# A change to a kernel

A Trainium2 kernel in Tile. Each change is traced through the code before it is run; then its result is given, and at the end why.

## The inputs

The reference program's inputs, by name, type and shape:

~~~text
x: float32 [1875, 256]
src: int32 [31875]
dst: int32 [31875]
edge_attr_32: float32 [31875, 32]
edge_type_8: int32 [31875]
edge_weight: float32 [31875]
L0_gnn_W1: float32 [4, 256, 256]
L0_gnn_b1: float32 [4, 256]
L0_gnn_W2: float32 [4, 256, 256]
L0_gnn_b2: float32 [4, 256]
L0_gnn_eW: float32 [4, 32, 256]
L0_gnn_eb: float32 [4, 256]
L0_gnn_eps: float32 [4]
L0_gnn_gamma: float32 [4, 256]
L0_gnn_beta: float32 [4, 256]
L0_ffn_attention_mask: float32 [8, 1, 1, 256]
L0_ffn_wr: float32 [256, 1]
L0_ffn_br: float32 [1]
L0_ffn_w1: float32 [256, 1024]
L0_ffn_b1: float32 [1024]
L0_ffn_w2: float32 [1024, 256]
L0_ffn_b2: float32 [256]
L1_gnn_W: float32 [8, 256, 256]
L1_gnn_attn_src: float32 [8, 32]
L1_gnn_attn_dst: float32 [8, 32]
L1_ffn_gate_w: float32 [256, 8]
L1_ffn_gate_b: float32 [8]
L1_ffn_w1: float32 [8, 256, 1024]
L1_ffn_b1: float32 [8, 1024]
L1_ffn_w2: float32 [8, 1024, 256]
L1_ffn_b2: float32 [8, 256]
L2_gnn_W1: float32 [256, 256]
L2_gnn_b1: float32 [256]
L2_gnn_W2: float32 [256, 256]
L2_gnn_b2: float32 [256]
L2_ffn_Wr: float32 [256, 8]
L2_ffn_br: float32 [8]
L2_ffn_ln_g: float32 [8, 256]
L2_ffn_ln_b: float32 [8, 256]
L2_ffn_W1: float32 [8, 256, 1024]
L2_ffn_b1: float32 [8, 1024]
L2_ffn_W2: float32 [8, 1024, 256]
L2_ffn_b2: float32 [8, 256]
L3_gnn_W: float32 [256, 256]
L3_gnn_b: float32 [256]
L3_ffn_gate_w: float32 [256, 16]
L3_ffn_gate_b: float32 [16]
L3_ffn_w1: float32 [16, 256, 512]
L3_ffn_b1: float32 [16, 512]
L3_ffn_w2: float32 [16, 512, 256]
L3_ffn_b2: float32 [16, 256]
L3_ffn_gamma: float32 [256]
L3_ffn_beta: float32 [256]
~~~

## The kernel

This version passes the check below. Parts that the changes do not touch are left out, as marked.

~~~python
from contextlib import ExitStack
import numpy as np
import concourse.bass as bass
import concourse.tile as tile
from concourse import mybir
from concourse._compat import with_exitstack
F32 = mybir.dt.float32
I32 = mybir.dt.int32
BF16 = mybir.dt.bfloat16
AF = mybir.ActivationFunctionType
ALU = mybir.AluOpType
AX = mybir.AxisListType
PSUM = bass.MemoryType.PSUM
DRAM = bass.MemoryType.DRAM
P = 128
N = 1875
NT = 15
NP = NT * P
# ... lines 19 to 21 left out
D = 256
KD = D // P
ED = 32
# ... lines 25 to 35 left out
WT = 18
WLAST = 12
WIN = [WT] * (NT - 1) + [WLAST]
WCOL = sum(WIN)
WG = 7
GN = 16
GT = 3
NG = NP // GN
GP = P // GN
GCOL = NG * GT
# ... lines 46 to 49 left out
def bcast(ap, n):
    return bass.AP(tensor=ap.tensor, offset=ap.offset, ap=[[0, P], [1, n]])
def by_tile(ap):
    return ap.rearrange("(t p) d -> p t d", p=P)
class Net:
    def __init__(self, ctx, tc, a, out):
        self.tc, self.nc, self.a, self.out = tc, tc.nc, a, out
        self.const = ctx.enter_context(tc.tile_pool(name="const", bufs=1))
        self.dram = ctx.enter_context(tc.tile_pool(name="dram", bufs=1, space=DRAM))
# ... lines 59 to 75 left out
        self.before = const.tile([P, P], F32, name="before")
        nc.vector.tensor_scalar(self.before, jp, 0.0, None, op0=ALU.is_lt)
# ... lines 78 to 112 left out
    def plan(self):
# ... lines 114 to 119 left out
        ) as ps:
# ... lines 121 to 126 left out
            rows = sb.tile([half, 2, 5, P], F32, name="rows")
            for h in range(2):
                for i0, n in ((2, 1), (0, 2), (3, 2)):
# ... lines 130 to 133 left out
                    nc.scalar.copy(rows[:, h, i0:i0 + n, :], t)
                nc.sync.dma_start(
                    self.lin.rearrange("i (h k p) -> h k i p", h=2, p=P)[h], rows[:, h])
# ... lines 137 to 141 left out
            long = sb.tile([P, ET - GT], F32, name="long")
            nc.vector.tensor_tensor(long, grp[:, GT:], grp[:, :ET - GT], ALU.is_equal)
# ... lines 144 to 149 left out
            nc.vector.tensor_tensor(fell, rows[:, :, 2, 0:P - 1], rows[:, :, 2, 1:P], ALU.is_gt)
# ... lines 151 to 160 left out
            nc.vector.tensor_scalar(n[:, NT - 1:NT], st[:, NT - 1:NT], -1.0,
                                    float(E + P * (WT - WLAST)), op0=ALU.mult, op1=ALU.add)
            most = sb.tile([1, 5], F32, name="most")
            nc.vector.tensor_reduce(most[:, 0:1], n, AX.X, ALU.max)
            nc.vector.tensor_scalar(most[:, 0:1], most[:, 0:1], float(P * WT), None, op0=ALU.is_le)
# ... lines 166 to 169 left out
            nc.vector.tensor_scalar(self.starts[:, 0:NT - 1], st[:, 0:NT - 1], float(EP - P * WT),
# ... lines 171 to 173 left out
    def windows(self):
        nc, tc, a = self.nc, self.tc, self.a
        one = self.wpool
# ... lines 177 to 188 left out
        ) as ps:
            first = sb.tile([P, NT, WT], F32, name="firstnode")
            nc.gpsimd.iota(first, pattern=[[P, NT], [0, WT]], base=0, channel_multiplier=0,
# ... lines 192 to 195 left out
            for t in range(NT):
                starts.append(nc.values_load(
                    self.starts[0:1, t:t + 1], engines=[mybir.EngineType.SP], min_val=0,
                    max_val=EP - P * WIN[t],
                    skip_runtime_bounds_check_because="counts of edges, held to the range"))
            for ts in groups:
                n = sum(WIN[t] for t in ts)
                c0 = ts[0] * WT
                w = sb.tile([n, 7, P], F32, name=f"rows{ts[0]}")
                for t in ts:
                    r = (t - ts[0]) * WT
                    nc.sync.dma_start(
                        w[r:r + WIN[t], 0:5, :],
                        self.lin[:, bass.ds(starts[t], P * WIN[t])].rearrange(
# ... lines 210 to 215 left out
                cs = slice(c0, c0 + n)
# ... lines 217 to 226 left out
    def group_rows(self, one, sb, ps):
# ... lines 228 to 232 left out
        for j in range(GP):
            lt = sb.tile([P, WCOL], F32, name="g_lt", bufs=2)
            nc.vector.tensor_scalar(lt, self.wdst, float(j * GN), None, op0=ALU.is_lt)
            n = (NT - 1) * WT
            nc.vector.tensor_reduce(less[:, :NT - 1, j:j + 1],
                                    lt[:, :n].rearrange("p (t j) -> p t j", j=WT), AX.X, ALU.add)
            nc.vector.tensor_reduce(less[:, NT - 1, j:j + 1], lt[:, n:], AX.X, ALU.add)
        pc = ps.tile([P, 2, GN * NT], F32, name="padj").rearrange("p i n -> p (i n)")[:, :NG]
        nc.tensor.matmul(pc, self.ones, less.rearrange("p t g -> p (t g)"), start=True, stop=True)
        at = sb.tile([1, NT, GP], F32, name="g_at")
        nc.vector.tensor_copy(at, self.starts[0:1, 0:NT, None].to_broadcast([1, NT, GP]))
        nc.vector.tensor_tensor(at, at, pc[0:1, :].rearrange("p (t g) -> p t g", g=GP), ALU.add)
        start = one.tile([1, NG], I32, name="g_start")
        nc.vector.tensor_scalar(start, at.rearrange("p t g -> p (t g)"), float(EP - GT * P), None,
                                op0=ALU.min)
        self.grows = []
        step = NG // 3
        n = step * GT
        for q in range(3):
            w = one.tile([n, 3, P], F32, name=f"g_rows{q}")
            for g in range(step):
                v = nc.values_load(start[0:1, q * step + g:q * step + g + 1],
                                   engines=[mybir.EngineType.SP], min_val=0, max_val=EP - GT * P,
                                   skip_runtime_bounds_check_because="counts of edges, held to the range")
                self.later(nc.sync.dma_start(
                    w[g * GT:(g + 1) * GT, :, :],
                    self.lin[0:5:2, bass.ds(v, GT * P)].rearrange("i (u p) -> u i p", p=P)))
            self.grows.append(w)
    def group_columns(self, q, sb, ps):
        nc = self.nc
        n = NG // 3 * GT
        w = self.grows[q]
        first = sb.tile([P, NG // 3, GT], F32, name="g_first")
        self.later(nc.gpsimd.iota(first, pattern=[[GN, NG // 3], [0, GT]], base=q * GN * (NG // 3),
                                  channel_multiplier=0, allow_small_or_imprecise_dtypes=True))
        cs = slice(q * n, (q + 1) * n)
        src = sb.tile([P, n], I32, name="g_src")
        high = sb.tile([P, n], I32, name="g_high")
        highf = sb.tile([P, n], F32, name="g_highf")
        for i in range(3):
            pt = ps.tile([P, 2, GN * NT], F32, name="padj").rearrange("p i n -> p (i n)")[:, :n]
            nc.tensor.transpose(pt, w[:, i, :], self.ident[:n, :n])
            if i == 0:
                nc.vector.tensor_copy(src, pt)
                nc.vector.tensor_scalar(high, src, P.bit_length() - 1, None,
                                        op0=ALU.logical_shift_right)
                nc.vector.tensor_copy(highf, high)
                nc.vector.scalar_tensor_tensor(self.grow[:, cs], highf, -float(P), pt,
                                               op0=ALU.mult, op1=ALU.add)
            elif i == 1:
                nc.vector.tensor_tensor(self.gcol[:, cs], pt, first.rearrange("p g u -> p (g u)"),
                                        ALU.subtract)
                nc.vector.scalar_tensor_tensor(self.gcol[:, cs], self.gcol[:, cs], float(NT),
                                               highf, op0=ALU.mult, op1=ALU.add)
            else:
                nc.vector.tensor_copy(self.gwt[:, cs], pt)
    def adjacency(self, pools):
        nc, pin = self.nc, self.later
        for pair in range(NG // 2):
            t, q = divmod(2 * pair, GP)
            if q == 0:
                self.adj_stage = pools["st"].tile([P, NT, P], F32, name="adj")
            pa = pools["ad"].tile([P, 2, GN * NT], F32, name="padj")
            for i in range(2):
                for u in range(GT):
                    c = (2 * pair + i) * GT + u
                    row = pools["r"].tile([P, P], F32, name="row")
                    pin(nc.vector.tensor_scalar(row, self.iota, self.grow[:, c:c + 1], None,
                                                op0=ALU.is_equal))
                    col = pools["c"].tile([P, GN * NT], F32, name="col")
                    pin(nc.vector.tensor_scalar(col, self.wide, self.gcol[:, c:c + 1],
                                                self.gwt[:, c:c + 1], op0=ALU.is_equal,
                                                op1=ALU.mult))
                    yield "rows"
                    pin(nc.tensor.matmul(pa[:, i, :], row, col, start=u == 0, stop=u == GT - 1))
                    if u < GT - 1 or i == 0:
                        yield "sum"
            pin(nc.scalar.copy(
                self.adj_stage[:, :, q * GN:(q + 2) * GN].rearrange("p a (i n) -> p i n a", i=2),
                pa.rearrange("p i (n a) -> p i n a", a=NT)))
            if q == GP - 2:
                nc.sync.dma_start(self.adj[t], self.adj_stage)
            yield "pair"
    def window_attrs(self, one, starts):
# ... lines 317 to 322 stand in the diff
            for i in range(4):
                rows = self.attr[i * ED:(i + 1) * ED, t]
                us = 2 if n >= 10 + 2 * i else 1
                if n >= 16:
                    nc.sync.dma_start(
                        rows.rearrange("d (u v) p -> d u (v p)", u=2),
                        v[:, :16 * P].rearrange("d (u i n) -> d i u n", u=2, i=4)[:, i])
                else:
                    for u in range(us):
                        o = (8 * u + 2 * i) * P
                        nc.sync.dma_start(rows[:, 2 * u:2 * u + 2].rearrange("d v p -> d (v p)"),
                                          v[:, o:o + 2 * P])
            if n > 16:
                i = t % 4
                nc.sync.dma_start(
                    self.tail[i * ED:(i + 1) * ED, t // 4].rearrange("d v p -> d (v p)"),
                    v[:, 16 * P:18 * P])
    def fast(self):
        with self.tc.tile_pool(name="win", bufs=1) as self.wpool:
            self.fast_layer0_gnn()
            self.layer0_ffn()
            self.fast_layer1_gnn()
            self.layer1_ffn()
            self.degrees()
            self.fast_layer2_gnn()
            self.layer2_ffn()
            self.fast_layer3_gnn()
            self.layer3_ffn()
        self.store()
    def slow(self):
        self.first_edges()
        self.prepare_experts()
        self.layer0_gnn()
        self.layer0_ffn()
        self.layer1_gnn()
        self.layer1_ffn()
        self.layer2_gnn()
        self.layer2_ffn()
        self.layer3_gnn()
        self.layer3_ffn()
        self.store()
    def store(self):
        full = N // P
        self.nc.sync.dma_start(by_tile(self.out[:full * P, :]), self.x[:, :full, :])
        self.nc.sync.dma_start(self.out[full * P:, :], self.x[:N - full * P, full, :])
    def member(self, out, c, weighted=False):
        nc = self.nc
        if weighted:
            nc.vector.tensor_scalar(out, self.iota, self.wdst[:, c:c + 1], self.wwt[:, c:c + 1],
                                    op0=ALU.is_equal, op1=ALU.mult)
        else:
            nc.vector.tensor_scalar(out, self.iota, self.wdst[:, c:c + 1], None, op0=ALU.is_equal)
    def norm_rows(self, out, x, sb):
        nc = self.nc
        st = sb.tile([P, 6], F32, name="n_st")
        mv = sb.tile([P, 2], F32, name="n_mv")
        nc.vector.bn_stats(st, x)
        nc.vector.bn_aggr(mv, st)
        ve = sb.tile([P, 1], F32, name="n_ve")
        nc.vector.tensor_scalar(ve, mv[:, 1:2], LN_EPS, None, op0=ALU.add)
        rs = sb.tile([P, 1], F32, name="n_rs")
        self.rsqrt(rs, ve, sb)
        nc.vector.tensor_scalar(out, x, mv[:, 0:1], rs, op0=ALU.subtract, op1=ALU.mult)
    def turned(self, out, x, ps, tag="mm"):
        nc = self.nc
        t = ps.tile([P, KD, P], F32, name=tag)
        for c in range(KD):
            nc.tensor.transpose(t[:, c, :], x[:, c * P:(c + 1) * P], self.ident)
        nc.scalar.copy(out, t)
    def fast_layer0_gnn(self):
        nc, tc, a = self.nc, self.tc, self.a
        with ExitStack() as ctx:
            one = ctx.enter_context(tc.tile_pool(name="q1", bufs=1))
            wp = ctx.enter_context(tc.tile_pool(name="qw", bufs=2))
            y = one.tile([P, NT, D], F32, name="y")
            self.adj = self.dram.tile([NT, P, NT, P], F32, name="adj")
            self.wide = one.tile([P, GN * NT], F32, name="wide")
            nc.gpsimd.iota(self.wide, pattern=[[1, GN * NT]], base=0, channel_multiplier=0,
                           allow_small_or_imprecise_dtypes=True)
            h = one.tile([P, NT, D], F32, name="hres")
            tables = [self.dram.tile([NP, D], F32, name=f"qt{l}") for l in range(4)]
            ebs = []
            for l in range(4):
                ebs.append(self.vector_row(one, a["L0_gnn_eb"][l], f"eb{l}"))
            with tc.tile_pool(name="qn", bufs=1) as sb:
                self.layernorm(y, self.x, sb)
                t0 = sb.tile([P, NT, D], F32, name="tab0")
                nc.vector.tensor_tensor(t0, y, ebs[0][:, None, :].to_broadcast([P, NT, D]),
                                        ALU.add)
                nc.sync.dma_start(by_tile(tables[0]), t0)
            starts = self.windows()
            w = self.gine_weights(0, wp)
            pools = {
                "g": ctx.enter_context(tc.tile_pool(name="qg", bufs=10)),
                "m": ctx.enter_context(tc.tile_pool(name="qm", bufs=4)),
                "s": ctx.enter_context(tc.tile_pool(name="qs", bufs=6)),
                "r": ctx.enter_context(tc.tile_pool(name="qr", bufs=4)),
                "e": ctx.enter_context(tc.tile_pool(name="qe", bufs=2)),
                "pe": ctx.enter_context(tc.tile_pool(name="qp", bufs=1, space=PSUM)),
                "pa": ctx.enter_context(tc.tile_pool(name="qa", bufs=2, space=PSUM)),
                "mm": ctx.enter_context(tc.tile_pool(name="qx", bufs=1, space=PSUM)),
                "ad": ctx.enter_context(tc.tile_pool(name="qd", bufs=1, space=PSUM)),
                "st": ctx.enter_context(tc.tile_pool(name="qt", bufs=1)),
                "c": ctx.enter_context(tc.tile_pool(name="qc", bufs=4)),
            }
            self.window_attrs(one, starts)
            with tc.tile_pool(name="gc", bufs=1) as sb:
                self.group_rows(one, sb, pools["ad"])
            pools["gc"] = ctx.enter_context(tc.tile_pool(name="gk", bufs=1))
            self.fast_gine(y, h, tables, ebs, w, wp, pools)
    def gine_weights(self, l, wp):
        nc, a = self.nc, self.a
        nxt = (l + 1) % 4
        w = {
            "w1": self.weight(wp, a["L0_gnn_W1"][l], "w1"),
            "w2": self.weight(wp, a["L0_gnn_W2"][l], "w2"),
            "b1": self.vector_col(wp, a["L0_gnn_b1"][l], D, "b1"),
            "b2": self.vector_row(wp, a["L0_gnn_b2"][l], "b2"),
            "eps": self.vector_row(wp, a["L0_gnn_eps"][l:l + 1], "eps", 1),
            "gam": self.vector_row(wp, a["L0_gnn_gamma"][nxt], "gam"),
# ... lines 443 to 451 stand in the diff
        nc, pin = self.nc, self.later
        AHEAD, GATHERS = 4, 8
        items = []
        for l in range(4):
            for t in range(NT):
                items += [(l, t, k) for k in range(WIN[t] // 2)]
        total = len(items)
        ws = {0: w}
        gs, pes, ms, ss, accs = {}, {}, {}, {}, {}
        def gather(q):
            l, t, k = items[q]
            gs[q] = pools["g"].tile([P, 2, D], F32, name="g")
            for v in range(2):
                c = t * WT + 2 * k + v
                self.gather(gs[q][:, v, :], tables[l], self.wsrc[:, c:c + 1])
# ... lines 467 to 477 stand in the diff
            c = t * WT + 2 * k
            ss[q] = pools["s"].tile([P, 2, P], F32, name="s")
            pin(nc.vector.tensor_tensor(
                ss[q], self.iota[:, None, :].to_broadcast([P, 2, P]),
                self.wdst[:, c:c + 2, None].to_broadcast([P, 2, P]), ALU.is_equal))
        def messages(q):
            l, t, k = items[q]
            g = gs.pop(q)
            m = pools["m"].tile([P, 2, D + 1 if l == 0 else D], F32, name="m")
            pin(nc.vector.tensor_tensor(g, g, pes.pop(q), ALU.add))
            pin(nc.scalar.activation(m[:, :, :D], g, AF.Relu))
            if l == 0:
                c = t * WT + 2 * k
                pin(nc.scalar.copy(m[:, :, D:], self.wwt[:, c:c + 2, None]))
            ms[q] = m
        def sums(q):
            l, t, k = items[q]
            if k == 0:
                accs[t] = pools["pa"].tile([P, D + 1 if l == 0 else D], F32, name="acc")
            m, s = ms.pop(q), ss.pop(q)
            end = k == WIN[t] // 2 - 1
            for v in range(2):
                pin(nc.tensor.matmul(accs[t], s[:, v, :], m[:, v, :], start=k == v == 0,
                                     stop=end and v == 1))
            return end
        adj = self.adjacency(pools)
        state = {"g": 0, "units": 0, "at": "pair"}
        def advance():
            state["at"] = next(adj, None)
            state["units"] += 1
        def gathers(to, layer):
            while state["g"] < min(to, total) and items[state["g"]][0] <= layer:
                gather(state["g"])
                state["g"] += 1
        gathers(GATHERS, 0)
        for q in range(AHEAD):
            edges(q)
        members(0)
        messages(0)
        node = None
        for q, (l, t, k) in enumerate(items):
            slot = l * NT + t
            if k == 0:
                if t == 2 and l < 3:
                    ws[l + 1] = self.gine_weights(l + 1, wp)
                if slot == NT + 3:
                    self.prepare_experts()
                if slot in (5, 10, 15):
                    while state["at"] != "pair":
                        advance()
                    self.group_columns(slot // 5 - 1, pools["gc"], pools["ad"])
# ... lines 529 to 568 stand in the diff
        for m in range(KD):
            for kc in range(KD):
                pin(nc.tensor.matmul(p1[:, m, :], w["w1"][:, kc, m * P:(m + 1) * P], zT[:, kc, :],
                                     start=kc == 0, stop=kc == KD - 1))
            pin(nc.scalar.activation(uT[:, m, :], p1[:, m, :], AF.Relu, bias=w["b1"][:, m:m + 1]))
        yield True
        p2 = ps.tile([P, KD, P], F32, name="mm")
        p2 = p2.rearrange("p c n -> p (c n)")
        for kc in range(KD):
            pin(nc.tensor.matmul(p2, uT[:, kc, :], w["w2"][:, kc, :], start=kc == 0,
                                 stop=kc == KD - 1))
        x = h[:, t, :]
        pin(nc.vector.tensor_tensor(x, skip if l else w["b2"], p2, ALU.add))
        st = sb.tile([P, 6], F32, name="n_st")
        mv = sb.tile([P, 2], F32, name="n_mv")
        pin(nc.vector.bn_stats(st, x))
        pin(nc.vector.bn_aggr(mv, st))
        ve = sb.tile([P, 1], F32, name="n_ve")
        pin(nc.vector.tensor_scalar(ve, mv[:, 1:2], LN_EPS, None, op0=ALU.add))
        sd = sb.tile([P, 1], F32, name="n_sd")
        pin(nc.scalar.activation(sd, ve, AF.Sqrt))
        yield True
        rs = sb.tile([P, 1], F32, name="n_rs")
        self.inverse(rs, ve, sd, sb)
        o = y[:, t, :]
        pin(nc.vector.scalar_tensor_tensor(o, x, mv[:, 0:1], w["gam"], op0=ALU.subtract,
# ... lines 595 to 600 stand in the diff
            row = sb.tile([P, D], F32, name="row")
            pin(nc.vector.tensor_tensor(row, o, ebs[l + 1], ALU.add))
            nc.sync.dma_start(tables[l + 1][t * P:(t + 1) * P, :], row)
    def fast_layer1_gnn(self):
        nc, tc, a = self.nc, self.tc, self.a
        width = D + H
        table = self.dram.tile([R * NP, width], F32, name="rq_h")
        with ExitStack() as ctx:
            keep = ctx.enter_context(tc.tile_pool(name="rq0", bufs=1))
            adst = keep.tile([P, NT, R, H], F32, name="adst")
            with ExitStack() as c2:
                one = c2.enter_context(tc.tile_pool(name="rq1", bufs=1))
                sb = c2.enter_context(tc.tile_pool(name="rq2", bufs=2))
                ps = c2.enter_context(tc.tile_pool(name="rqp", bufs=2, space=PSUM))
                att = one.tile([P, KD, 2 * H], F32, name="att")
                nc.vector.memset(att, 0.0)
                for i, n in enumerate(("L1_gnn_attn_src", "L1_gnn_attn_dst")):
                    for h in range(H):
                        q = (h % 4) * HD
                        nc.sync.dma_start(att[q:q + HD, h // 4, i * H + h:i * H + h + 1],
                                          a[n][h:h + 1, :].rearrange("o d -> d o"))
                xl = one.tile([P, NT, D], F32, name="xl")
                self.layernorm(xl, self.x, one)
                xT = one.tile([P, KD, NP], F32, name="xT")
                self.transposed(xT, xl, ps)
                for r in range(R):
                    w = self.weight(sb, a["L1_gnn_W"][r], "w")
                    wx = sb.tile([P, KD, D + 2 * H], F32, name="wx")
                    nc.sync.dma_start(wx[:, :, :D],
                                      a["L1_gnn_WT"][r].rearrange("(c p) m -> p c m", p=P))
                    for c in range(KD):
                        pa = ps.tile([P, 2 * H], F32, name="pa")
                        for kc in range(KD):
                            nc.tensor.matmul(pa, w[:, kc, c * P:(c + 1) * P], att[:, kc, :],
                                             start=kc == 0, stop=kc == KD - 1)
                        nc.vector.tensor_copy(wx[:, c, D:], pa)
                    hr = sb.tile([P, NT, width], F32, name="hr")
                    for t in range(NT):
                        p = ps.tile([P, D + 2 * H], F32, name="ph")
                        for kc in range(KD):
                            nc.tensor.matmul(p, xT[:, kc, t * P:(t + 1) * P], wx[:, kc, :],
                                             start=kc == 0, stop=kc == KD - 1)
                        nc.scalar.copy(hr[:, t, :], p[:, :width])
                        nc.vector.tensor_copy(adst[:, t, r, :], p[:, width:])
                    nc.sync.dma_start(by_tile(table[r * NP:(r + 1) * NP, :]), hr)
            with ExitStack() as c2:
                one = c2.enter_context(tc.tile_pool(name="rq3", bufs=1))
                hot = one.tile([P, WCOL, R], F32, name="typehot")
                nc.vector.tensor_tensor(
                    hot, self.iota[:, None, :R].to_broadcast([P, WCOL, R]),
                    self.wtype[:, :, None].to_broadcast([P, WCOL, R]), ALU.is_equal)
                ad3 = one.tile([P, 3, NT, R * H], BF16, name="ad3")
                with tc.tile_pool(name="rqr", bufs=1) as sb:
                    rest = sb.tile([P, 2, NT, R * H], F32, name="adrest")
                    self.in_three([ad3[:, i] for i in range(3)],
                                  adst.rearrange("p t r h -> p t (r h)"),
                                  [rest[:, i] for i in range(2)])
                pools = {
                    "g": c2.enter_context(tc.tile_pool(name="rqg", bufs=4)),
                    "k": c2.enter_context(tc.tile_pool(name="rqk", bufs=3)),
                    "s": c2.enter_context(tc.tile_pool(name="rqs", bufs=2)),
                    "o": c2.enter_context(tc.tile_pool(name="rqo", bufs=1)),
                    "b": c2.enter_context(tc.tile_pool(name="rqb", bufs=2)),
                    "pt": c2.enter_context(tc.tile_pool(name="rqt", bufs=2, space=PSUM)),
                    "pz": c2.enter_context(tc.tile_pool(name="rqz", bufs=2, space=PSUM)),
                    "pm": c2.enter_context(tc.tile_pool(name="rqm", bufs=1, space=PSUM)),
                    "pa": c2.enter_context(tc.tile_pool(name="rqa", bufs=2, space=PSUM)),
                }
                stage = {}
                for t in range(NT + 2):
                    if t < NT:
                        stage[t] = self.attention_edges(t, table, ad3, hot, pools)
                    if 0 <= t - 1 < NT:
                        self.attention_scores(stage[t - 1], pools)
                    if 0 <= t - 2 < NT:
                        self.attention_sums(stage.pop(t - 2), pools)
                    if 0 <= t - 1 < NT:
                        self.attention_weights(stage[t - 1], pools)
    def in_three(self, out, x, rest):
        nc = self.nc
# ... lines 681 to 685 left out
    def attention_edges(self, t, table, ad3, hot, pools):
        nc = self.nc
        n = WIN[t]
        c0 = t * WT
        sb = pools["b"]
# ... lines 691 to 696 left out
        row = pools["o"].tile([P, n * P], F32, name="dstrow")
        nc.sync.dma_start(row, self.lin[2:3, bass.ds(self.wstarts[t], n * P)].to_broadcast([P, n * P]))
# ... lines 699 to 728 left out
    def attention_scores(self, a, pools):
        nc = self.nc
        t, g, sc = a["t"], a["g"], a["sc"]
        n = WIN[t]
        c0 = t * WT
        sb, ps = pools["b"], pools["pt"]
# ... lines 735 to 755 left out
    def attention_weights(self, a, pools):
        nc = self.nc
        t, g, sc, s16, sT, fm3 = (a[k] for k in ("t", "g", "sc", "s16", "sT", "fm3"))
        n = WIN[t]
        sb = pools["b"]
# ... lines 761 to 787 left out
    def attention_sums(self, a, pools):
        nc = self.nc
        t, g, s = a["t"], a["g"], a["s"]
        n = WIN[t]
        sb = pools["b"]
# ... lines 793 to 839 left out
    def fast_layer2_gnn(self):
        nc, tc, a = self.nc, self.tc, self.a
        with tc.tile_pool(name="q2a", bufs=1) as ap, tc.tile_pool(name="q2", bufs=1) as one:
            ws = [self.gcn_weights(one, i, a[f"L2_gnn_W{i}"], a[f"L2_gnn_b{i}"]) for i in (1, 2)]
# ... lines 844 to 859 left out
            self.fast_gcn("d0", y, adj, ws[0], relu)
            self.fast_gcn("d1", y, adj, ws[1], softmax)
    def fast_layer3_gnn(self):
        nc, tc, a = self.nc, self.tc, self.a
        with tc.tile_pool(name="q3a", bufs=1) as ap, tc.tile_pool(name="q3", bufs=1) as one:
            ws = self.gcn_weights(one, 3, a["L3_gnn_W"], a["L3_gnn_b"])
# ... lines 866 to 874 left out
            self.fast_gcn("d2", xl, adj, ws, add)
# ... lines 876 to 900 left out
    def gather(self, out, table, at):
        self.nc.gpsimd.indirect_dma_start(
            out=out, out_offset=None, in_=table,
            in_offset=bass.IndirectOffsetOnAxis(ap=at, axis=0))
    def scatter(self, table, at, in_, add):
        kw = {"compute_op": ALU.add} if add else {}
        return self.nc.gpsimd.indirect_dma_start(
            out=table, out_offset=bass.IndirectOffsetOnAxis(ap=at, axis=0),
# ... lines 909 to 912 left out
    def apart(self, g, ins):
        self.tc.declare_no_dep(ins.ins, group=f"apart{g}",
                               reason="each row is written once in the group")
# ... lines 916 to 922 left out
    def behind(self, ins, first):
        self.tc.add_manual_dep(
            ins.ins, first.ins.name,
            mybir.DependencyInfo(mybir.DependencyClass.Sync, mybir.DependencyReason.DATA),
            reason="reads rows that the other wrote")
    def tables(self, name, width):
# ... lines 929 to 969 left out
    def transposed(self, out, x, ps, rows=NP):
        nc = self.nc
        for r0 in range(0, rows, CW):
            n = min(CW, rows - r0)
# ... lines 974 to 983 left out
    def vector_row(self, sb, ap, name, n=D):
# ... lines 985 to 996 left out
    def added_up(self, out, tabs, sb, width, first=None):
        nc = self.nc
        for c, t in enumerate(tabs):
            part = sb.tile([P, NT, width], F32, name="part")
            nc.sync.dma_start(part, by_tile(t[0:NP, :]))
            if c == 0 and first is None:
# ... lines 1003 to 1005 left out
    def gine(self, l, y, out, skip):
# ... lines 1007 to 1010 left out
        tabs = self.tables(f"gs{l}_", width)
        with ExitStack() as ctx:
# ... lines 1013 to 1017 left out
            ew = one.tile([ED + 1, D], F32, name="ew")
            nc.sync.dma_start(ew[0:ED, :], a["L0_gnn_eW"][l])
            nc.sync.dma_start(ew[ED:ED + 1, :], a["L0_gnn_eb"][l:l + 1, :])
            for k in range(ET):
                if k % EG == 0:
                    at = ea.tile([ED + 1, EG * P], F32, name="at")
                    nc.sync.dma_start(at[0:ED, :], a["edge_attr_32"][:, k * P:(k + EG) * P])
                    nc.vector.memset(at[ED:ED + 1, :], 1.0)
# ... lines 1026 to 1029 left out
                nc.tensor.matmul(pe, at[:, j * P:(j + 1) * P], ew, start=True, stop=True)
# ... lines 1031 to 1036 left out
        with ExitStack() as ctx:
# ... lines 1038 to 1043 left out
            b2 = self.vector_row(one, a["L0_gnn_b2"][l], "b2")
# ... lines 1045 to 1064 left out
            for t in range(NT):
# ... lines 1066 to 1069 left out
                nc.vector.tensor_tensor(out[:, t, :], b2 if skip is None else skip[:, t, :], p2,
                                        ALU.add)
            if skip is not None:
                nc.vector.tensor_tensor(out, out, b2[:, None, :].to_broadcast([P, NT, D]), ALU.add)
    def spread(self, k, m, width, tabs, sb, ps, weighted=False):
        nc = self.nc
        t = self.dst_row(k, ps)
        s = sb.tile([P, P], F32, name="same")
# ... lines 1078 to 1082 left out
        po = ps.tile([P, width], F32, name="sums")
# ... lines 1084 to 1107 left out
    def ffn_block(self, pools, xT, w1, w2, b1, fc, act, chunk, done):
        nc = self.nc
        sb, ps, po = pools
        cols = slice(chunk * CW, (chunk + 1) * CW)
# ... lines 1112 to 1152 left out
        at = sb.tile([P, NT], F32, name="fm_at")
# ... lines 1154 to 1171 left out
    def gates(self, out, hots, ws, sb, e):
        nc = self.nc
        shape = [P, NT, e]
        nc.vector.tensor_tensor(out, hots[0], ws[0][:, :, None].to_broadcast(shape), ALU.mult)
        nc.vector.tensor_tensor(hots[1], hots[1], ws[1][:, :, None].to_broadcast(shape), ALU.mult)
        nc.vector.tensor_tensor(out, out, hots[1], ALU.add)
    def layer0_ffn(self):
        nc, tc, a = self.nc, self.tc, self.a
        keep = N // 2 - 1
        with ExitStack() as ctx:
# ... lines 1182 to 1188 left out
            b2 = self.vector_row(one, a["L0_ffn_b2"], "b2")
# ... lines 1190 to 1199 left out
                row = sb.tile([P, NP], F32, name="row")
# ... lines 1201 to 1211 left out
                at = sb.tile([P, N], F32, name="at")
# ... lines 1213 to 1233 left out
            def done(t, p):
                y = pools[0].tile([P, D], F32, name="y")
                nc.vector.tensor_tensor(y, b2, p, ALU.add)
# ... lines 1237 to 1241 left out
    def layer1_ffn(self):
# ... lines 1243 to 1247 left out
        with ExitStack() as ctx:
# ... lines 1249 to 1298 left out
            wp = ctx.enter_context(tc.tile_pool(name="f1w", bufs=2))
            sb = ctx.enter_context(tc.tile_pool(name="f1h", bufs=2))
            ps = ctx.enter_context(tc.tile_pool(name="f1q", bufs=2, space=PSUM))
            for e in range(R):
                w1 = self.weight(wp, a["L1_ffn_w1"][e], "w1")
                w2 = self.weight(wp, a["L1_ffn_w2"][e], "w2")
                b1 = self.vector_col(wp, a["L1_ffn_b1"][e], 4 * D, "b1")
                b2 = self.vector_row(wp, a["L1_ffn_b2"][e], "b2")
# ... lines 1307 to 1322 left out
                for i in range(CH):
# ... lines 1324 to 1329 left out
                    nc.vector.tensor_tensor(ye[:n], p2[:n], b2[:n], ALU.add)
# ... lines 1331 to 1373 left out
    def small_columns(self, name, en, vectors, sb):
        nc, a = self.nc, self.a
        w = sum(n // P for _, n in vectors)
# ... lines 1377 to 1386 left out
    def assign(self, hots, en, sb, ps):
        nc = self.nc
        tiles = most_tiles(en)
        shape = [P, NT, en]
        both = sb.tile(shape, F32, name="both")
        nc.vector.tensor_tensor(both, hots[0], hots[1], ALU.add)
        nc.vector.tensor_tensor(both, both, self.valid[:, :, None].to_broadcast(shape), ALU.mult)
        flat = both.rearrange("p t e -> p (t e)")
        within = ps.tile(shape, F32, name="within")
        nc.tensor.matmul(within.rearrange("p t e -> p (t e)"), self.upto, flat, start=True, stop=True)
        total = ps.tile(shape, F32, name="total")
        nc.tensor.matmul(total.rearrange("p t e -> p (t e)"), self.ones, flat, start=True, stop=True)
        seen = sb.tile([P, NT + 1, en], F32, name="seen")
        nc.vector.memset(seen[:, 0, :], -1.0)
        for t in range(NT):
            nc.vector.tensor_tensor(seen[:, t + 1, :], seen[:, t, :], total[:, t, :], ALU.add)
# ... lines 1403 to 1425 left out
        at = sb.tile(shape, F32, name="at")
# ... lines 1427 to 1442 left out
    def dispatch(self, slots, at, ws, rows):
        nc = self.nc
        g = self.group()
        for i in range(2):
            nc.vector.tensor_copy(rows[:, :, i, D:D + 1], ws[i][:, :, None])
            nc.vector.tensor_scalar(rows[:, :, i, D + 1:], self.token[:, :, None], float(i * NP), None,
                                    op0=ALU.add)
        for t in range(NT):
            for i in range(2):
                self.apart(g, self.scatter(slots, at[i][:, t:t + 1], rows[:, t, i, :], False))
        return self.complete(g)
    def few_experts(self, pre, act, en, f, expert, filled, slots, outs, small, acc, w1n, w2n,
# ... lines 1455 to 1459 left out
        with ExitStack() as ctx:
            wp = ctx.enter_context(tc.tile_pool(name=f"{pre}w", bufs=2))
# ... lines 1462 to 1465 left out
            for k in range(most_tiles(en)):
                e = nc.values_load(expert[0:1, k:k + 1], engines=[mybir.EngineType.SP], min_val=0,
                                   max_val=en - 1,
                                   skip_runtime_bounds_check_because="held to the last expert")
                x = sb.tile([P, SH, D + 2], F32, name="xe")
                self.behind(nc.sync.dma_start(x, by_tile(slots[k * SL:(k + 1) * SL, :])), filled)
                w1 = wp.tile([P, KD, f], F32, name="w1")
                nc.sync.dma_start(w1, a[w1n][bass.ds(e, 1)].rearrange("o (c p) m -> p (o c) m", p=P))
                v = wp.tile([P, w], F32, name="cols")
                nc.sync.dma_start(v, small.rearrange("(e p) w -> e p w", p=P)[bass.ds(e, 1)]
                                  .rearrange("o p w -> p (o w)"))
                w2 = wp.tile([P, fc, D], F32, name="w2")
                nc.sync.dma_start(w2, a[w2n][bass.ds(e, 1)].rearrange("o (c p) m -> p (o c) m", p=P))
# ... lines 1479 to 1516 left out
    def gated_biases(self, acc, gate, en, b2n, sb, ps):
        nc = self.nc
        b2 = sb.tile([en, D], F32, name="b2")
        nc.sync.dma_start(b2, self.a[b2n])
        for t in range(NT):
# ... lines 1522 to 1526 left out
            nc.tensor.matmul(pb, gT, b2, start=True, stop=True)
# ... lines 1528 to 1536 left out
    def layer2_ffn(self):
        nc, tc, a = self.nc, self.tc, self.a
        with ExitStack() as ctx:
            one = ctx.enter_context(tc.tile_pool(name="f2", bufs=1))
            rows = one.tile([P, NT, 2, D + 2], F32, name="rows")
            ex = ExitStack()
            with ex:
# ... lines 1544 to 1563 left out
                self.layernorm(rows[:, :, 0, 0:D], xl, sb)
                nc.scalar.copy(rows[:, :, 1, 0:D], rows[:, :, 0, 0:D])
                filled = self.dispatch(self.room2[0], at, tops, rows)
# ... lines 1567 to 1571 left out
    def layer3_ffn(self):
        nc, tc, a = self.nc, self.tc, self.a
        en = 16
        with ExitStack() as ctx:
            one = ctx.enter_context(tc.tile_pool(name="f3", bufs=1))
            y = one.tile([P, NT, D], F32, name="y")
            rows = one.tile([P, NT, 2, D + 2], F32, name="rows")
            ex = ExitStack()
            with ex:
# ... lines 1581 to 1599 left out
                for i in range(2):
                    nc.scalar.copy(rows[:, :, i, 0:D], y)
                filled = self.dispatch(self.room3[0], at, [w0, ex_], rows)
# ... lines 1603 to 1613 left out
    def layer1_gnn(self):
# ... lines 1615 to 1617 left out
        at = self.dram.tile([R * NP, 2 * H], F32, name="rg_a")
        am = self.dram.tile([NP, H], F32, name="rg_m")
        maxs = self.tables("rg_mx", H)
        sums = self.tables("rg_s", width)
# ... lines 1622 to 1715 left out
        row = ps.tile([P, H, P], F32, name="srow")
# ... lines 1717 to 1740 left out
    def gcn(self, pre, x, w_ap, b_ap, out):
        nc, tc = self.nc, self.tc
        table = self.dram.tile([NP, D], F32, name=f"{pre}t")
        tabs = self.tables(f"{pre}s", D)
# ... lines 1745 to 1808 left out
def _laid_out(inputs):
# ... lines 1810 to 1813 left out
    a.pop("L0_ffn_attention_mask")
    more = EP - E
# ... lines 1816 to 1820 left out
    a["edge_attr_32"] = np.ascontiguousarray(np.pad(a["edge_attr_32"], ((0, more), (0, 0))).T)
# ... lines 1822 to 1838 left out
~~~

## The check

Each version is built for the chip and then run in the instruction-level simulator with its race detector on. The run must end, and the outputs must be finite and agree with the reference within bounds. A version can fail by a data race, a semaphore race, a deadlock, NaN or inf, wrong values, a read of memory that it has not written, or a refusal by the build. The simulator fills memory that was never written with NaN and refuses most reads of bytes that still belong to an earlier tile. Tile gives a tile its slot at its first write; tiles of one tag take their slots in the order in which the code first writes them, while other ready work may be reordered; a deadlock over slots is found when the kernel is built.

## Change 1, to the kernel above

~~~diff
--- before.py
+++ after.py
@@ -317,6 +317,8 @@
         nc = self.nc
         self.attr = one.tile([P, NT, 4, P], F32, name="w_attr")
         self.tail = one.tile([P, -(-NT // 4), 2, P], F32, name="w_tail")
+        nc.vector.memset(self.attr[:, NT - 1], 0.0)
+        nc.vector.memset(self.tail[:, NT // 4], 0.0)
         for t in range(NT):
             n = WIN[t]
             v = self.a["edge_attr_32"][:, bass.ds(starts[t], P * n)]
@@ -443,9 +445,10 @@
             "bet": self.vector_row(wp, a["L0_gnn_beta"][nxt], "bet"),
         }
         nc.vector.tensor_scalar(w["eps"], w["eps"], 1.0, None, op0=ALU.add)
-        ew = wp.tile([P, D], F32, name="ew")
+        ew = wp.tile([P, 4, D], F32, name="ew")
+        nc.vector.memset(ew, 0.0)
         for i in range(4):
-            nc.sync.dma_start(ew[i * ED:(i + 1) * ED, :], a["L0_gnn_eW"][l])
+            nc.sync.dma_start(ew[i * ED:(i + 1) * ED, i, :], a["L0_gnn_eW"][l])
         w["ew"] = ew
         return w
     def fast_gine(self, y, h, tables, ebs, w, wp, pools):
@@ -467,11 +470,10 @@
         def edges(q):
             l, t, k = items[q]
             i = k % 4 if k < 8 else t % 4
-            rows = slice(i * ED, (i + 1) * ED)
-            at = self.attr[rows, t, k // 4 * 2:] if k < 8 else self.tail[rows, t // 4]
+            at = self.attr[:, t, k // 4 * 2:] if k < 8 else self.tail[:, t // 4]
             pes[q] = pools["pe"].tile([P, 2, D], F32, name=f"pe{q % 4}")
             for v in range(2):
-                pin(nc.tensor.matmul(pes[q][:, v, :], at[:, v, :], ws[l]["ew"][rows, :],
+                pin(nc.tensor.matmul(pes[q][:, v, :], at[:, v, :], ws[l]["ew"][:, i, :],
                                      start=True, stop=True))
         def members(q):
             l, t, k = items[q]
@@ -529,40 +531,45 @@
             if q + AHEAD < total:
                 edges(q + AHEAD)
             end = sums(q)
-            if end and t == NT - 1:
-                for _ in self.fast_gine_node(l, t, accs.pop(t), y, h, tables, ebs, ws[l], pools):
+            last = end and t == NT - 1
+            if last:
+                for _ in node or ():
                     pass
-            elif node is not None:
-                node = next(node, None) and node
-            if end and t < NT - 1:
                 node = self.fast_gine_node(l, t, accs.pop(t), y, h, tables, ebs, ws[l], pools)
-                next(node)
-            gathers(q + 1 + GATHERS, l if not (end and t == NT - 1) else l + 1)
-            while state["units"] * (total - 110) < (q - 90) * 2 * NG * GT and state["at"]:
-                advance()
+                for _ in node:
+                    pass
+            gathers(q + 1 + GATHERS, l + 1 if last else l)
             if q + 1 < total:
                 members(q + 1)
                 messages(q + 1)
+            if end and not last:
+                for _ in node or ():
+                    pass
+                node = self.fast_gine_node(l, t, accs.pop(t), y, h, tables, ebs, ws[l], pools)
+            for _ in node or ():
+                break
+            while state["units"] * (total - 110) < (q - 90) * 2 * NG * GT and state["at"]:
+                advance()
         while state["at"]:
             advance()
     def fast_gine_node(self, l, t, acc, y, h, tables, ebs, w, pools):
         nc, pin = self.nc, self.later
         sb, ps = pools["e"], pools["mm"]
-        yield True
         if l == 0:
             pin(nc.vector.tensor_scalar(self.deg[:, t:t + 1], acc[:, D:D + 1], 1.0, None,
                                         op0=ALU.add))
         z = sb.tile([P, D], F32, name="z")
         pin(nc.vector.scalar_tensor_tensor(z, y[:, t, :], w["eps"], acc[:, :D], op0=ALU.mult,
                                            op1=ALU.add))
+        if l:
+            skip = sb.tile([P, D], F32, name="skip")
+            pin(nc.vector.tensor_tensor(skip, h[:, t, :], w["b2"], ALU.add))
+        yield True
         zT = sb.tile([P, KD, P], F32, name="zT")
         pz = ps.tile([P, KD, P], F32, name="mm")
         for c in range(KD):
             pin(nc.tensor.transpose(pz[:, c, :], z[:, c * P:(c + 1) * P], self.ident))
         pin(nc.scalar.copy(zT, pz))
-        if l:
-            skip = sb.tile([P, D], F32, name="skip")
-            pin(nc.vector.tensor_tensor(skip, h[:, t, :], w["b2"], ALU.add))
         yield True
         p1 = ps.tile([P, KD, P], F32, name="mm")
         uT = sb.tile([P, KD, P], F32, name="uT")
@@ -595,6 +602,7 @@
                                            op1=ALU.mult))
         pin(nc.vector.scalar_tensor_tensor(o, o, rs, w["bet"], op0=ALU.mult, op1=ALU.add))
         pin(nc.scalar.activation(o, o, AF.Relu))
+        yield True
         if l == 3:
             pin(nc.vector.tensor_tensor(self.x[:, t, :], self.x[:, t, :], o, ALU.add))
         else:
~~~

### Trace

1. The hunks in order.
 - `window_attrs`: two vector memsets, on `self.attr[:, NT - 1]` ([128, 4, 128]) and `self.tail[:, NT // 4]` ([128, 2, 128]), before the loads.
 - `gine_weights`: `ew` grows from [128, 256] to [128, 4, 256], is memset, then receives four DMAs at `[i*32:(i+1)*32, i, :]`.
 - `edges`: both operands now span all 128 partitions; `ew[:, i, :]` selects the group.
 - `fast_gine`: the node's steps and `advance()` move behind `members` and `messages`, and there are explicit drains.
 - `fast_gine_node`: the first yield goes, `skip` moves up with a new yield behind it, and one yield is added before the final write.

2. Who writes the bytes of `attr` that a 128-row matmul now reads? For t = 0..13, n = 18, each i writes `rows` with u = 2 and v = 2, so all four blocks of all four 32-row groups are written. For t = 14, n = 12: `us = 2 if n >= 10 + 2 * i else 1` gives 2, 2, 1, 1. Blocks 2 and 3 of partitions 64..127 get no DMA. At t = 14, k = 4 and 5 read `attr[:, 14, 2:]` over all partitions, including those. The memset covers `attr[:, 14]`, so they hold 0.0.

3. `tail` has -(-15//4) = 4 entries. Entries 0..2 get i = 0..3 from t = 0..11. Entry 3 gets i = 0 (t = 12) and i = 1 (t = 13); t = 14 has n = 12 and writes none. Partitions 64..127 of entry 3 would be NaN, but `NT // 4` = 3 is exactly the entry cleared. Memset and later DMAs overlap within one tile, and Tile orders such write-after-write pairs.

4. Does the full contraction give the same sum? For k = 5, i = 1 and u = 1: the wanted data are partitions 32..63, blocks 2 and 3. `ew[:, 1, :]` is non-zero only where the DMA with i = 1 wrote, partitions 32..63. The other 96 rows multiply finite edge attributes by 0.0. For k = 8, t = 13, i = 1: `tail[:, 3]` holds t = 13's data in partitions 32..63 and t = 12's in 0..31; the latter meets zeros. For t = 14, k stops at 5. Shapes are lhsT [128, 128] and rhs [128, 256], and the output is 256 fp32 columns, 1 KiB of one bank.

5. The two matmuls v = 0 and v = 1 each have `start=True` in one bank. The second clears written-bits but not data, as the Trainium skill's PSUM page states, and nothing accumulates further on v = 0. With one full row tile, no two row tiles meet in a bank.

6. Space: `ew` goes from 1 KiB to 4 KiB in a pool of two, so 6 KiB per partition more. The visible large tiles are: attr 30, tail 4, y, h and x 45, the stage 7.5, g 20, m 8, s 6, r and c 5.8, wp about 22.1, e about 10.5, ebs 4, window and group rows and columns about 17 KiB. That comes to roughly 180 KiB, plus left-out constants, against about 208 KiB usable. The exact total cannot be formed; expert preparation is left out too.

7. Slot reuse of `ew`: `gine_weights(l + 1)` is issued at t = 2, k = 0 of layer l. With two slots, layer 2's `ew` takes layer 0's slot. Its last reader is an edge matmul for q = 131, issued at q = 127; layer 1's t = 2 starts at q = 132 + 18 = 150. All readers are earlier in the code, and the memset waits only for them. `w["eps"]` is last read in node (0, 14), at q = 131, also earlier.

8. Does `for _ in node or (): break` close the generator? The variable `node` still holds it, so it stays suspended and resumes at the next trip. A finished generator yields nothing, and `None or ()` is empty. The first trips (q = 0..7) therefore do nothing.

9. A middle tile: at q = 8, `sums` ends t = 0. Then members(9) and messages(9) run, the node is created and its first segment (deg, z) is issued. Six segments are separated by five yields, so the final segment runs at q = 13. The next end is q = 17. The node is finished, and only one node is alive on tags `mm` (one buffer), `z` and `skip`.

10. Last tile: t = 13 ends at q = 125. Segments run at q = 125..130, finishing at t = 14's k = 4. q = 131 is `last`; the drain finds nothing, node 14 runs in full and writes `tables[1]` rows 1792..1919. Only afterwards does `gathers(..., l + 1)` issue gathers of layer 1. Every table write precedes its first gather in the code, so the new yield before the `row` DMA leaves none behind. At q = 527, l = 3: node 14 drains, `self.x` is updated, and `q + 1 < total` is false.

11. Could `acc` be overwritten before z reads it? `pa` has two slots. acc(t = 0) is read in segment one at q = 8; acc(t = 1) begins at q = 9 in the other slot, and acc(t = 2) at q = 18, after the reader in code order. At l = 0 `deg` reads column 256 in the same segment. `skip` reads `h[:, t, :]` in segment one, before segment four overwrites it, and only one node touches that row.

12. Ring tags: `pe{q % 4}` has one buffer; `edges(q + 4)` reuses the bank of q, whose reader `messages(q)` was issued at trip q-1. That is unchanged. `g` has ten slots with at most eight waiting after the gathers.

13. Adjacency: `advance()` has the same threshold, merely later in the trip. It begins at q = 91. group_columns run at q = 45, 90 and 132. By the end of q = 131 about 71 of 720 units have run, some 36 columns of 360; the first 120 were written at q = 45. Before `group_columns`, `while state["at"] != "pair"` closes the open `padj` tile, which has one buffer. That still holds, since the loop reads the state and not the place of the call.

14. Weighing: no ordering or initialisation fault was found. The riskiest new access is the 128-partition read of `tail[:, 3]` and `attr[:, 14, 2:]`, closed by the two memsets. What remains is the 6 KiB of SBUF and the unseen body of `later`. The forecast is that the version passes.

Verdict before the run: it passes the check (chance of passing: 88 in 100).

### Result

The version passed the check. It also gave the right result on a Trainium2 chip.

## Why change 1 passed

A near version failed with a data race:

~~~text
PsumBankConflict: PSUM bank conflict (core 0): PE WRITE(pe0_1150) and the earlier PE WRITE(pe0_1150) both use PSUM bank 0, partitions 0-31, and nothing orders them: the earlier instruction is PE instruction #34 and engine PE is only synchronized with PE instructions through #32. PSUM collision: two Tensor Engine matmuls from different row tiles (stationary operands at SBUF partitions 0 and 64, tiling mode 32x128) write the same PSUM bank quadrant (partitions 0-127 and 0-127) without ordering. The PE array runs different row tiles of one tiling mode concurrently; on trn2 this is NRT error 1004 (PSUM_COLLISION) at 4 or more fp32 columns per matmul and silently wrong sums at 1-2 columns.
[cut]
~~~

From that version to this one (the hunks that bear on the fault; 6 others are left out):

~~~diff
--- before.py
+++ after.py
@@ -316,11 +316,28 @@
     def window_attrs(self, one, starts):
         nc = self.nc
-        self.attr = one.tile([P, NT, -(-WT // 4), P], F32, name="w_attr")
+        self.attr = one.tile([P, NT, 4, P], F32, name="w_attr")
+        self.tail = one.tile([P, -(-NT // 4), 2, P], F32, name="w_tail")
+        nc.vector.memset(self.attr[:, NT - 1], 0.0)
+        nc.vector.memset(self.tail[:, NT // 4], 0.0)
         for t in range(NT):
-            v = self.a["edge_attr_32"][:, bass.ds(starts[t], P * WIN[t])].rearrange(
-                "d (j p) -> d j p", p=P)
+            n = WIN[t]
+            v = self.a["edge_attr_32"][:, bass.ds(starts[t], P * n)]
             for i in range(4):
-                k = -(-(WIN[t] - i) // 4)
-                nc.sync.dma_start(self.attr[i * ED:(i + 1) * ED, t, 0:k, :], v[:, i:WIN[t]:4, :])
+                rows = self.attr[i * ED:(i + 1) * ED, t]
+                us = 2 if n >= 10 + 2 * i else 1
+                if n >= 16:
+                    nc.sync.dma_start(
+                        rows.rearrange("d (u v) p -> d u (v p)", u=2),
+                        v[:, :16 * P].rearrange("d (u i n) -> d i u n", u=2, i=4)[:, i])
+                else:
+                    for u in range(us):
+                        o = (8 * u + 2 * i) * P
+                        nc.sync.dma_start(rows[:, 2 * u:2 * u + 2].rearrange("d v p -> d (v p)"),
+                                          v[:, o:o + 2 * P])
+            if n > 16:
+                i = t % 4
+                nc.sync.dma_start(
+                    self.tail[i * ED:(i + 1) * ED, t // 4].rearrange("d v p -> d (v p)"),
+                    v[:, 16 * P:18 * P])
     def fast(self):
         with self.tc.tile_pool(name="win", bufs=1) as self.wpool:
@@ -429,12 +446,13 @@
         }
         nc.vector.tensor_scalar(w["eps"], w["eps"], 1.0, None, op0=ALU.add)
-        ew = wp.tile([P, D], F32, name="ew")
+        ew = wp.tile([P, 4, D], F32, name="ew")
+        nc.vector.memset(ew, 0.0)
         for i in range(4):
-            nc.sync.dma_start(ew[i * ED:(i + 1) * ED, :], a["L0_gnn_eW"][l])
+            nc.sync.dma_start(ew[i * ED:(i + 1) * ED, i, :], a["L0_gnn_eW"][l])
         w["ew"] = ew
         return w
     def fast_gine(self, y, h, tables, ebs, w, wp, pools):
         nc, pin = self.nc, self.later
-        AHEAD, GATHERS = 3, 8
+        AHEAD, GATHERS = 4, 8
         items = []
         for l in range(4):
@@ -452,12 +470,10 @@
         def edges(q):
             l, t, k = items[q]
-            if q % 2 == 0:
-                both["pe"] = pools["pe"].tile([P, 2, 2, D], F32, name=f"pe{q // 2 % 2}")
-            pes[q] = both["pe"][:, :, q % 2, :]
+            i = k % 4 if k < 8 else t % 4
+            at = self.attr[:, t, k // 4 * 2:] if k < 8 else self.tail[:, t // 4]
+            pes[q] = pools["pe"].tile([P, 2, D], F32, name=f"pe{q % 4}")
             for v in range(2):
-                j = 2 * k + v
-                rows = slice(j % 4 * ED, (j % 4 + 1) * ED)
-                pin(nc.tensor.matmul(pes[q][:, v, :], self.attr[rows, t, j // 4, :],
-                                     ws[l]["ew"][rows, :], start=True, stop=True))
+                pin(nc.tensor.matmul(pes[q][:, v, :], at[:, v, :], ws[l]["ew"][:, i, :],
+                                     start=True, stop=True))
         def members(q):
             l, t, k = items[q]
~~~

The easiest break was in the edge matmuls. In the near version `pes[q] = both["pe"][:, :, q % 2, :]` put two consecutive items into each 2 KiB bank, while `rows = slice(j % 4 * ED, (j % 4 + 1) * ED)` with `j = 2 * k + v` moved the operands by 64 partitions from one item to the next. For k = 0 and 1 at v = 0 these start at 0 and 64, likely the message's pair on `pe0`: different row tiles writing one bank with no order. The message gives the rule, and the Trainium skill's PSUM page agrees.

Now `at = self.attr[:, t, k // 4 * 2:]` (or `self.tail[:, t // 4]`) and `ws[l]["ew"][:, i, :]` contract over all 128 partitions, so no two row tiles exist. Each item also owns a bank, `[P, 2, D]` fp32 = 2 KiB. The kernel before the change was protected by that bank plus one `i` for both `v`.

Full contraction needs defined zeros. `nc.vector.memset(ew, 0.0)` removes the three foreign groups, and the memsets on `self.attr[:, NT - 1]` and `self.tail[:, NT // 4]` cover partitions 64 to 127 that no DMA fills: blocks 2 and 3 of t = 14, and tail entry 3. Without them the edge matmuls would read memory that the kernel has not written, which the check refuses whatever the weights are (not run). The node's table write still precedes the next layer's gathers.

The trace in hindsight. Steps 2 to 5 decided it: unwritten partitions cleared, foreign weights zero, and one full row tile per matmul. The recount holds: 132 items a layer, a node in six segments at q = 8 to 13, tile 13 finished at q = 130, 71 of 720 units by q = 131, and eight gathers waiting in ten slots. Step 6 could not form the space total, and step 14 left the body of `later` open; the accepted build settles the 6 KiB for this version, and the check together with the chip's right result shows no harm from `later`.

To carry over. When 32-row matmuls are widened to 128 rows with zero-padded weights, check that each bank no longer receives different row tiles, and that every newly read partition of the data operand is written or cleared, since a zero weight does not cancel NaN.
